# A change to a kernel

A Trainium2 kernel in raw Bass. Each change is traced through the code before it is run; then its result is given, and at the end why.

## The inputs

From the reference program:

~~~python
kernel_name = 'mk_decoder_postln_d4_seqx_r8_8aa329'
~~~

The reference program's inputs, by name, type and shape:

~~~text
x: float32 [4, 512, 128]
ctx_1024: float32 [4, 154, 128]
mask_BxS2_bf1: bool [4, 154]
mask_1x1xSxS2_bk0: bool [1, 1, 512, 154]
L0_attn_Wq: float32 [128, 128]
L0_attn_bq: float32 [128]
L0_attn_Wk: float32 [128, 128]
L0_attn_bk: float32 [128]
L0_attn_Wv: float32 [128, 128]
L0_attn_bv: float32 [128]
L0_attn_Wo: float32 [128, 128]
L0_attn_bo: float32 [128]
L0_xattn_w_q: float32 [128, 128]
L0_xattn_b_q: float32 [128]
L0_xattn_w_k: float32 [128, 128]
L0_xattn_b_k: float32 [128]
L0_xattn_w_v: float32 [128, 128]
L0_xattn_b_v: float32 [128]
L0_xattn_w_out: float32 [128, 128]
L0_xattn_b_out: float32 [128]
L0_ffn_w1: float32 [512, 128]
L0_ffn_conv_w: float32 [512, 1, 3]
L0_ffn_conv_b: float32 [512]
L0_ffn_w2: float32 [128, 512]
L1_attn_Wqkv: float32 [384, 128]
L1_attn_Wproj: float32 [128, 128]
L1_attn_bproj: float32 [128]
L1_xattn_Wq: float32 [128, 128]
L1_xattn_bq: float32 [128]
L1_xattn_Wk: float32 [128, 128]
L1_xattn_bk: float32 [128]
L1_xattn_Wv: float32 [128, 128]
L1_xattn_bv: float32 [128]
L1_xattn_Wo: float32 [128, 128]
L1_xattn_bo: float32 [128]
L1_ffn_router_w: float32 [128, 16]
L1_ffn_gate_w: float32 [16, 128, 128]
L1_ffn_up_w: float32 [16, 128, 128]
L1_ffn_down_w: float32 [16, 128, 128]
L2_attn_W_qkv: float32 [128, 384]
L2_attn_W_o: float32 [128, 128]
L2_xattn_Wq: float32 [8, 8]
L2_xattn_Wk: float32 [8, 8]
L2_xattn_Wv: float32 [8, 8]
L2_xattn_Wo: float32 [128, 128]
L2_xattn_bo: float32 [128]
L2_ffn_w1_w: float32 [512, 128]
L2_ffn_w1_s: float32 [512]
L2_ffn_w2_w: float32 [512, 128]
L2_ffn_w2_s: float32 [512]
L2_ffn_h1_w: float32 [512, 512]
L2_ffn_h1_s: float32 [512]
L2_ffn_h2_w: float32 [512, 512]
L2_ffn_h2_s: float32 [512]
L2_ffn_w3_w: float32 [128, 512]
L2_ffn_w3_s: float32 [128]
L3_attn_W: float32 [128, 128]
L3_attn_b: float32 [128]
L3_xattn_Wq: float32 [128, 128]
L3_xattn_bq: float32 [128]
L3_xattn_Wk: float32 [128, 128]
L3_xattn_bk: float32 [128]
L3_xattn_Wv: float32 [128, 128]
L3_xattn_bv: float32 [128]
L3_xattn_Wo: float32 [128, 128]
L3_xattn_bo: float32 [128]
L3_ffn_Wg: float32 [8, 128, 128]
L3_ffn_Wu: float32 [8, 128, 128]
L3_ffn_Wd: float32 [8, 128, 128]
L3_ffn_Wr: float32 [128, 8]
L3_ffn_temperature: float32 [1]
~~~

## The kernel

This version passes the check below. Parts that the changes do not touch are left out, as marked.

~~~python
from contextlib import ExitStack
from dataclasses import dataclass
import numpy as np
import concourse.bass as bass
from concourse import mybir
ALU = mybir.AluOpType
ACT = mybir.ActivationFunctionType
AX = mybir.AxisListType
F32 = mybir.dt.float32
BF16 = mybir.dt.bfloat16
U8 = mybir.dt.uint8
U32 = mybir.dt.uint32
B, S, D, H, DH = 4, 512, 128, 16, 8
KC, KP = 154, 160
REM = KC - 128
QT = S // 128
# ... lines 17 to 22 left out
HALF, HH = 64, H // 2
PIECE_ROWS = 6 * DH
ROW_MASK, ROW_M, ROW_END = 48, 51, 54
RUNS_Q = [(0, 3, 0), (3, 2, 0), (5, 1, 0)]
RUNS_K = [(0, 3, 0), (3, 2, 1), (5, 1, 2)]
PACK = [
    ("ident", 128), ("center", 128), ("mean", 128), ("eps", 1), ("zero", 1),
# ... lines 30 to 48 left out
NPACK = _at
WIDE = [("f2.w1", 512), ("f2.w2", 512), ("f2.h1", 2048), ("f2.h2", 2048), ("f2.w3", 512)]
WAT, _at = {}, 0
for _name, _width in WIDE:
    WAT[_name] = (_at, _width)
    _at += _width
NWIDE = _at
CONST = [("ident", 128), ("tri_qk", 128), ("tri_kq", 128), ("rep", 128), ("lower", 128), ("ones", 128),
         ("mq3", 320), ("mr3", 256), ("band", 1152)]
CAT, _at = {}, 0
for _name, _width in CONST:
# ... lines 60 to 65 stand in the diff
    cross: bool
    rope: bool
    causal: bool
    scale: float
    mask: str
LAYERS = [
    Cfg(name="L0a", cross=False, rope=True, causal=True, scale=1.0, mask=""),
    Cfg(name="L0x", cross=True, rope=False, causal=False, scale=8 ** -0.5, mask=""),
    Cfg(name="L1x", cross=True, rope=False, causal=False, scale=8 ** -0.5, mask="keys"),
    Cfg(name="L2a", cross=False, rope=True, causal=True, scale=1.0, mask=""),
    Cfg(name="L2x", cross=True, rope=False, causal=False, scale=8 ** -0.5, mask="full"),
    Cfg(name="L3x", cross=True, rope=False, causal=False, scale=8 ** -0.5, mask="causal"),
# ... lines 78 to 85 left out
BIAS_AT = {"L0a": 0, "L0x": 4, "L1x": 6, "L3x": 8}
def max_units(L):
    if L.cross:
        return [(b, i, min(3, HH * QT - i)) for i in range(0, HH * QT, 3) for b in range(2)]
    per_bank = {3: 1, 2: 1, 1: 2, 0: 4}
    return [(b, t * HH + h, per_bank[t]) for t in (3, 2, 1, 0) for h in range(0, HH, per_bank[t]) for b in range(2)]
def pair_units(L):
    if L.cross:
        out = []
        for gp in range(2):
            out.append(("rem", gp))
# ... lines 97 to 103 left out
def value_blocks(L):
    units = pair_units(L)
    out = []
    for n, u in enumerate(units):
        if u[0] == "keys" and u[3][-1] == 1:
            where = [n - 1, n] if len(u[3]) == 1 else [n, n]
            if L.cross:
                out.append((n, u[1], 0, True, True, where, units.index(("rem", u[1] // 2))))
            else:
                out.append((n, u[1], u[2], u[2] == 0, u[2] == QT - 1, where, None))
    return out
SETUP_DONE = 16
# ... lines 116 to 118 left out
for _li, _b in FRONTS:
    PAIR_BASE.append(PAIR_BASE[-1] + len(pair_units(LAYERS[_li])))
    BLOCK_BASE.append(BLOCK_BASE[-1] + len(value_blocks(LAYERS[_li])))
    SELECT_BASE.append(SELECT_BASE[-1] + (0 if LAYERS[_li].cross else len(pair_units(LAYERS[_li]))))
def operand_dmas(F):
    L = LAYERS[FRONTS[F][0]]
    return 12 + 2 * (L.mask == "keys" or (L.name == "L2a" and FRONTS[F][1] < 3))
# ... lines 126 to 132 left out
def plan(grp):
    items = []
    def at(pos, kind, F, i=0):
        items.append((pos, len(items), kind, F, i))
    for F, (li, b) in enumerate(FRONTS):
        if li not in GROUPS[grp]:
            continue
        L = LAYERS[li]
        names = projections(L)
        for i in range(len(names)):
            at(F - 1 + 0.04 + 0.03 * i, "project", F, i)
        at(F - 1 + 0.30, "load", F)
        units = max_units(L)
        for u in range(len(units)):
            at(F + 0.80 * u / len(units), "max", F, u)
        at(F + 0.81, "split", F)
        at(F + 0.84, "turn", F)
        pairs, step = pair_units(L), 0.98 / len(pair_units(L))
        lag = 1 if L.cross else 2
        for n in range(len(pairs)):
            at(F + 1.06 + step * n, "pair", F, n)
        for k, blk in enumerate(value_blocks(L)):
            done = F + 1.06 + step * (blk[0] + lag + 0.1)
            at(done, "value", F, k)
            if blk[4]:
                at(done + 0.02, "copy", F, blk[1])
                at(done + 0.06, "out", F, blk[1])
                if blk[1] == 3:
                    for j, kind in enumerate(("mix", "wo", "mean", "x")):
                        at(done + 0.14 + 0.08 * j, kind, F)
# ... lines 163 to 166 left out
for _plan in PLANS:
    for _kind, _F, _i in _plan:
        if _kind in ("project", "max", "turn", "out", "mix", "wo", "mean"):
            FILL[(_kind, _F, _i)] = len(FREED_AFTER)
            if _kind in ("turn", "mix", "mean") or (_kind == "project" and _i == len(projections(LAYERS[FRONTS[_F][0]])) - 1):
                _a += 1
                FREED_AFTER.append(("ring_freed_act", _a))
            else:
                _v += 1
                FREED_AFTER.append(("ring_freed_dve", _v))
# ... lines 177 to 185 left out
for _t in TAILS:
    MISC_BASE.append(MISC_BASE[-1] + (0 if _t[0] == "attn" else 3))
# ... lines 188 to 192 left out
def program(nc, d, out):
    with ExitStack() as ctx:
        def sb(name, shape, dt=F32):
            return ctx.enter_context(nc.sbuf_tensor(name, shape, dt))
        sems = {}
        def sem(name):
            if name not in sems:
                sems[name] = ctx.enter_context(nc.semaphore(name))
            return sems[name]
        pack = sb("pack", [128, NPACK])
        const = sb("const", [128, NCONST], BF16)
        XT = sb("XT", [128, B, S])
        CT = sb("CT", [128, B, KP])
        tables = sb("tables", [128, 4, S])
        QH = [sb(f"QH{i}", [128, HH * S], BF16) for i in range(3)]
        KH = [sb(f"KH{i}", [128, HH * S], BF16) for i in range(3)]
        VA = [sb(f"VA{i}", [128, QT, H, 32]) for i in range(3)]
        WORK = sb("WORK", [128, 21 * S])
        def part(at, n):
            return WORK[:, at * S:(at + n) * S]
        PB = part(0, 12).rearrange("p (n i s) -> p n i s", n=NSLOT, i=2)
        US = part(12, 4).rearrange("p (g s) -> p g s", g=4)
        TQ, TK, TRQ, TRK, RES = (part(16 + i, 1) for i in range(5))
        HQ, HK = sb("HQ", [128, 3, S], BF16), sb("HK", [128, 3, S], BF16)
        MX = sb("MX", [128, H * QT])
        MR = sb("MR", [128, H * QT])
        MP = sb("MP", [128, QT, 2, 3, HH], BF16)
        MT = sb("MT", [48, S], BF16)
        RD = sb("RD", [128, 4 * QT * 4])
        OK = [sb(f"OK{i}", [128, QT, D]) for i in range(2)]
        OT, YT, YC, SQ, RS = (sb(n, [128, S]) for n in ("OT", "YT", "YC", "SQ", "RS"))
        LV = SQ
        BO = sb("BO", [128, 7])
        MQ2 = sb("MQ2", [128, QT, KP], BF16)
        MT2 = sb("MT2", [128, S], BF16)
        MR2 = sb("MR2", [128, S], BF16)
        MU = sb("MU", [128, QT * KP], U8)
        MU2 = sb("MU2", [128, S], U8)
        MU3 = sb("MU3", [32, S], U8)
        MU4 = sb("MU4", [128, B * KP], U8)
        MF = sb("MF", [128, B, KP])
        MK = sb("MK", [3, HH, KP], BF16)
        MKF = sb("MKF", [3, KP])
        mconst = sb("mconst", [3, 1])
        ps = ctx.enter_context(nc.psum_tensor("ps", [128, 8, S], F32))
# ... lines 238 to 243 stand in the diff
        XQT = part(3, 1)
        HC, HS, HQT = (part(4 + 4 * i, 4).rearrange("p (c s) -> p c s", c=FC) for i in range(3))
        HR = part(16, 1)
        W0S, W0M, W0R = (part(17, 1)[:, 2 * i:2 * i + 2] for i in range(3))
        AM, SC, IV = (part(17, 1)[:, 8 * i + 8:8 * i + 16] for i in range(3))
        QKV1 = [part(i, 1)[:, 0:384].rearrange("p (w h e) -> p w h e", w=3, h=H) for i in range(2)]
        PR1, PV1 = ([part(2 + 8 * i + 4 * k, 4) for k in range(2)] for i in range(2))
        SC1 = [part(18, 1)[:, i * 256:(i + 1) * 256].rearrange("p (h g) -> p h g", h=H) for i in range(2)]
        MH1 = [part(19, 1)[:, 16 * i:16 * i + 16] for i in range(2)]
        RH1 = [part(19, 1)[:, 32 + 16 * i:48 + 16 * i] for i in range(2)]
        OH1 = [part(19, 1)[:, 128 + 128 * i:256 + 128 * i].rearrange("p (h e) -> p h e", h=H) for i in range(2)]
        OT1 = part(20, 1)
        EW = [part(0, 2)[:, i * 384:(i + 1) * 384] for i in range(2)]
        HID = [part(2 + i, 1) for i in range(2)]
        SG = [part(4 + i, 1) for i in range(2)]
        ACC = part(6, 4).rearrange("p (b t d) -> p b t d", b=B, t=QT)
        WC, E16 = (part(10, 1)[:, i * 256:(i + 1) * 256].rearrange("p (n e) -> p n e", e=NE) for i in range(2))
        OHF = part(11, 1).rearrange("p (n k e) -> p n k e", k=2, e=NE)
        OHB, OHS = (part(12, 1).bitcast(BF16)[:, i * 512:(i + 1) * 512].rearrange("p (n e) -> p n e", e=2 * NE)
                    for i in range(2))
        T8, I8F = (part(13, 1)[:, i * 128:(i + 1) * 128].rearrange("p (n e) -> p n e", e=8) for i in range(2))
        I8 = part(14, 1)[:, 0:128].bitcast(U32).rearrange("p (n e) -> p n e", e=8)
        RM = part(14, 1)[:, 128:144]
        R3 = [part(15, 1)[:, i * 128:(i + 1) * 128].rearrange("p (n e) -> p n e", e=NE3) for i in range(4)]
        WW = part(0, 11)
        SG2 = [part(11 + i, 1) for i in range(2)]
        G0, G1 = (part(13 + 4 * i, 4).rearrange("p (c s) -> p c s", c=FC) for i in range(2))
        FT3 = part(0, 1)
        FK3 = part(1, 1).rearrange("p (t d) -> p t d", t=QT)
        P3, PT3 = (part(2 + 4 * i, 4).rearrange("p (t s) -> p t s", t=QT) for i in range(2))
        M3, L3S, L3R = (part(10, 1)[:, i * 16:(i + 1) * 16] for i in range(3))
        OUT = part(0, 4).rearrange("p (b t d) -> p b t d", b=B, t=QT)
        def WWIDE(name, lo, n):
            return WW[:, WAT[name][0] + lo:WAT[name][0] + lo + n]
        def W(name, lo=0, n=None):
            a, w = AT[name]
            return pack[:, a + lo:a + (w if n is None else lo + n)]
        def C(name, lo=0, n=None):
            a, w = CAT[name]
            return const[:, a + lo:a + (w if n is None else lo + n)]
        RING, NRING, EXPB, UB, MISC = 0, 3, 3, 7, 7
        def keys_of(L):
# ... lines 286 to 291 stand in the diff
        def QROWS(F, b, rows):
            return QH[F % 3][HALF * b:HALF * b + rows, :].rearrange("p (h s) -> p h s", s=S)
        def KROWS(F, b, rows):
            nk = keys_of(LAYERS[FRONTS[F][0]])
            return KH[F % 3][HALF * b:HALF * b + rows, 0:HH * nk].rearrange("p (h s) -> p h s", s=nk)
        def scratch_of(F, which):
            nk = keys_of(LAYERS[FRONTS[F][0]]) if which else S
            return scratch[F % 2, which, 0:3 * D * nk].rearrange("(b a e h s) -> b a e h s", b=2, a=3, e=DH, h=HH)
        block = ctx.enter_context(nc.Block())
        def tail_x(stage_i, b):
            return stage_i - B + b + 1
# ... lines 303 to 310 left out
        def _(pe):
            filled = sem("ring_filled")
            def ring(kind, F, i=0):
                n = FILL[(kind, F, i)]
                if n >= NRING:
                    freed, count = FREED_AFTER[n - NRING]
                    pe.wait_ge(sem(freed), count)
                return ps[:, RING + n % NRING, :]
            def project(F, i):
# ... lines 320 to 324 left out
                src = CT[:, b, :] if L.cross and name[1] != "q" else XT[:, b, :]
                w = W(f"{L.name}.{name}") if name == "wv" else WROWS(L, i)
                bank = ring("project", F, i)
                if name != "wv":
                    mm = pe.matmul(bank[:, 0:src.shape[1]], w, src, start=True, stop=True)
                elif L.cross:
                    pe.matmul(bank[:, 0:128], src[:, 0:128], w, start=True, stop=True)
                    for j in range(4):
                        mm = pe.matmul(bank[32 * j:32 * j + 32, 128:256], src[:, 128:160], w, start=True, stop=True,
                                       skip_group_check=True)
                else:
                    for t in range(QT):
# ... lines 337 to 367 stand in the diff
                for t in range(QT):
                    mm = pe.transpose(bank[0:48, t * 128:t * 128 + 128], MP[:, t].rearrange("p b a h -> p (b a h)"),
                                      C("ident"))
                mm.then_inc(filled, 1)
            def score_pair(F, n):
                L = LAYERS[FRONTS[F][0]]
                N = PAIR_BASE[F] + n
                if n == 0:
                    pe.wait_ge(sem(f"maxima_loaded{F % 2}"), 32 * (F // 2 + 1))
                if N >= 2:
                    pe.wait_ge(sem("exp_done"), N - 1)
                bank = ps[:, EXPB + 2 * (N % 2):EXPB + 2 * (N % 2) + 2, :]
                u = pair_units(L)[n]
                qr, kr = ([rows(F, b, ROW_END) for b in range(2)] for rows in (QROWS, KROWS))
                masked = L.mask in ("full", "causal")
                if u[0] == "keys":
                    _, g, kt, jjs = u
                    q0 = 128 * kt if L.causal else 0
                    for i, jj in enumerate(jjs):
                        for b in range(2):
# ... lines 388 to 409 stand in the diff
                L = LAYERS[FRONTS[F][0]]
                V = VA[F % 3]
                last, g, kt, first, stops, where, rem = value_blocks(L)[k]
                if L.causal:
                    pe.wait_ge(sem("selected"), SELECT_BASE[F] + last + 1)
                else:
                    pe.wait_ge(sem("exp_done"), PAIR_BASE[F] + last + 1)
                if first and 4 * F + g >= 1:
                    pe.wait_ge(sem("outputs_copied"), 4 * F + g)
                q0 = 128 * kt if L.causal else 0
                for j in range(4):
                    jj, b = divmod(j, 2)
                    at = q0 if where[0] != where[1] else jj * (S - q0)
                    mm = pe.matmul(ps[32 * j:32 * j + 32, UB, q0:S], V[:, kt, 4 * g + j, :],
                                   PB[:, (PAIR_BASE[F] + where[jj]) % NSLOT, b, at:at + S - q0],
                                   start=first, stop=stops and rem is None, skip_group_check=True)
                if rem is not None:
                    slot = (PAIR_BASE[F] + rem) % NSLOT
                    for j in range(4):
                        jj, b = divmod(j, 2)
                        r = 32 * (2 * (g % 2) + jj)
                        mm = pe.matmul(ps[32 * j:32 * j + 32, UB, :], V[r:r + REM, 1, 4 * g + j, :],
                                       PB[r:r + REM, slot, b, :], start=False, stop=True,
                                       tile_position=(r, 32 * j), skip_group_check=True)
                mm.then_inc(sem("values_done"), 1)
            def turn_outputs(F, g):
                bank = ring("out", F, g)
                pe.wait_ge(sem("outputs_copied"), 4 * F + g + 1)
                for t in range(QT):
                    mm = pe.transpose(bank[:, t * 128:t * 128 + 128], US[:, g, t * 128:t * 128 + 128], W("ident"))
                mm.then_inc(filled, 1)
            def turn_back(F):
                bank = ring("mix", F)
                consumed(pe, "out", F, 3)
                for t in range(QT):
                    mm = pe.transpose(bank[:, t * 128:t * 128 + 128], OK[F % 2][:, t, :], W("ident"))
                mm.then_inc(filled, 1)
            def mix_outputs(F):
                bank = ring("wo", F)
# ... lines 449 to 452 left out
                pe.matmul(bank, W(f"{LAYERS[li].name}.wo"), OT[:], start=(F >= B), stop=True).then_inc(filled, 1)
            def mean_square(F):
                bank = ring("mean", F)
                pe.wait_ge(sem("squared"), TAIL_OF[("attn", F)] + 1)
                pe.matmul(bank, W("mean"), SQ[:], start=True, stop=True).then_inc(filled, 1)
# ... lines 458 to 461 left out
            def tail(T, stage):
                bank = ps[:, MISC, :]
                if stage == 6:
                    pe.wait_ge(sem("summed"), MISC_BASE[T] // 3 + 1)
                    mm = pe.matmul(bank, W("center"), YT[:], start=True, stop=True)
                else:
                    pe.wait_ge(sem("squared"), T + 1)
                    mm = pe.matmul(bank, W("mean"), SQ[:], start=True, stop=True)
                mm.then_inc(sem("misc_filled"), 1)
            def attention(grp):
# ... lines 472 to 479 stand in the diff
                        score_pair(F, i)
                    elif kind == "value":
                        value_block(F, i)
                    elif kind == "out":
                        turn_outputs(F, i)
                    elif kind == "mix":
                        turn_back(F)
                    elif kind == "wo":
                        mix_outputs(F)
                    elif kind == "mean":
# ... lines 490 to 495 left out
            def ffn0():
# ... lines 497 to 499 left out
                for b in range(B):
# ... lines 501 to 504 left out
                    for t in range(QT):
                        mm = pe.transpose(ps[:, 0, t * 128:t * 128 + 128], XT[:, b, t * 128:t * 128 + 128], W("ident"))
                    mm.then_inc(sem("x0_turned"), 1)
                    pe.wait_ge(sem("q0_rounded"), b + 1)
                    for t in range(QT):
                        mm = pe.transpose(ps[:, 1, t * 128:t * 128 + 128], XQ[:, t, :], W("ident"))
# ... lines 511 to 518 left out
                    for t in range(QT):
# ... lines 520 to 523 left out
                        for c in range(FC):
                            mm = pe.transpose(ps[:, 0, c * 128:c * 128 + 128], HS[:, c, t * 128:t * 128 + 128], W("ident"))
# ... lines 526 to 529 left out
                        for c in range(FC):
                            mm = pe.transpose(ps[:, 1, c * 128:c * 128 + 128], HR[:, c * 128:c * 128 + 128], W("ident"))
# ... lines 532 to 539 left out
            def heads1():
                all_x(STAGE_FIRST[("heads", 1)])
                def turn(n):
                    b, t = divmod(n, QT)
# ... lines 544 to 546 left out
                    pe.transpose(ps[:, 2 + b % 2, t * 128:t * 128 + 128], OH1[n % 2].rearrange("p h e -> p (h e)"),
                                 W("ident")).then_inc(sem("mixed1_turned"), 1)
# ... lines 549 to 553 left out
                for n in range(B * QT):
                    b, t = divmod(n, QT)
# ... lines 556 to 563 left out
            def routing(stage, ne, router, turned):
                all_x(STAGE_FIRST[("ffn", stage)])
                for n in range(B * QT):
                    b, t = divmod(n, QT)
                    mm = pe.matmul(ps[:, 6, n * ne:n * ne + ne], XT[:, b, t * 128:t * 128 + 128], W(router),
                                   start=True, stop=True, skip_group_check=True)
                mm.then_inc(sem(turned), 1)
            def ranks():
                pe.wait_ge(sem("onehots"), 1)
                for n in range(B * QT):
                    o = ps[:, 7, n * 2 * NE:n * 2 * NE + 2 * NE]
                    pe.wait_ge(sem("onehot_sums"), n + 1)
                    pe.matmul(o, C("lower"), OHB[:, n, :], start=(n == 0), stop=False, skip_group_check=True)
                    mm = pe.matmul(o, C("ones"), OHS[:, n, :], start=False, stop=True, skip_group_check=True)
                mm.then_inc(sem("ranked"), 1)
            def experts(stage, ne):
                pre = f"e{stage}"
                units = ne * B
                def down(n):
                    e, b = divmod(n, B)
# ... lines 584 to 586 left out
                    for t in range(QT):
                        mm = pe.matmul(ps[:, 4 + n % 2, t * 128:t * 128 + 128], HID[n % 2][:, t * 128:t * 128 + 128],
                                       EW[e % 2][:, 256:384], start=True, stop=True, skip_group_check=True)
                    mm.then_inc(sem(pre + "_down"), 1)
                for n in range(units):
                    e, b = divmod(n, B)
# ... lines 593 to 602 left out
                down(units - 1)
                for b in range(B):
                    T = TAIL_OF[(f"ffn{stage}", b)]
                    pe.wait_ge(sem(pre + "_added"), units - B + b + 1)
                    bank = misc(T)
                    for t in range(QT):
                        mm = pe.transpose(bank[:, t * 128:t * 128 + 128], ACC[:, b, t, :], W("ident"))
                    mm.then_inc(sem("misc_filled"), 1)
                    ffn_tail(f"ffn{stage}", b)
            def ffn2():
                all_x(STAGE_FIRST[("ffn", 2)])
                pe.wait_ge(sem("wide_loaded"), 16)
                for b in range(B):
# ... lines 616 to 623 left out
                    for l, name, src in ((0, "f2.h1", G0), (1, "f2.h2", G1)):
# ... lines 625 to 627 left out
                        for c in range(FC):
# ... lines 629 to 631 left out
                            for i in range(FC):
                                mm = pe.matmul(ps[:, 2 + k % 2, :], WWIDE(name, i * 512 + c * 128, 128), src[:, i, :],
# ... lines 634 to 642 left out
            def self3():
                all_x(STAGE_FIRST[("self3", 0)])
                for b in range(B):
# ... lines 646 to 648 left out
                    for t in range(QT):
                        mm = pe.matmul(ps[:, 1, t * 128:t * 128 + 128], XT[:, b, t * 128:t * 128 + 128], W("L3a.w"),
                                       start=True, stop=True, skip_group_check=True)
                    mm.then_inc(sem("f3_ready"), 1)
                    pe.wait_ge(sem("f3_copied"), 2 * b + 2)
                    for t in range(QT):
# ... lines 655 to 660 left out
                        for piece in range(3):
                            mm = pe.matmul(bank[:, lo * 128:hi * 128], C("ident"),
                                           C("band", piece * 384 + (lo - t + 1) * 128, (hi - lo) * 128),
                                           start=False, stop=(piece == 2))
                        mm.then_inc(sem("scores3"), 1)
                    for t in range(QT):
# ... lines 667 to 670 left out
                        for kt in range(QT):
                            mm = pe.transpose(ps[:, 4 + n % 2, kt * 128:kt * 128 + 128], P3[:, t, kt * 128:kt * 128 + 128],
                                              W("ident"))
# ... lines 674 to 683 left out
            pe.wait_ge(sem("setup"), SETUP_DONE)
            pe.wait_ge(sem("x_loaded"), 16)
            pe.wait_ge(sem("weights_arranged"), len(LAYERS) + 1)
            for name, at in BIAS_AT.items():
                n = 4 if name == "L0a" else 2
                pe.matmul(ps[:, MISC - 1, at:at + n], WP[:, 0:D], W(f"{name}.bq", 0, n), start=True, stop=True,
                          skip_group_check=True).then_inc(sem("biases_arranged"), 1)
            pe.wait_ge(sem("wo_centred"), len(LAYERS))
            for i, L in enumerate(LAYERS):
                bv = W(f"{L.name}.bv") if f"{L.name}.bv" in AT else W("zero")
                bo = W(f"{L.name}.bo") if f"{L.name}.bo" in AT else W("zero")
                pe.matmul(ps[:, MISC, i:i + 1], W(f"{L.name}.wo"), bv, start=True, stop=False)
                mm = pe.matmul(ps[:, MISC, i:i + 1], W("center"), bo, start=False, stop=True)
            mm.then_inc(sem("bias_ready"), 1)
# ... lines 698 to 703 stand in the diff
            attention(1)
            routing(1, NE, "f1.router", "logits1")
            ranks()
            experts(1, NE)
            attention(2)
            ffn2()
            self3()
            attention(3)
            routing(3, NE3, "f3.router", "logits3")
            experts(3, NE3)
            for b in range(B):
# ... lines 715 to 717 left out
                for t in range(QT):
                    mm = pe.transpose(ps[:, b, t * 128:t * 128 + 128], XT[:, b, t * 128:t * 128 + 128], W("ident"))
                mm.then_inc(sem("result_turned"), 1)
        @block.vector
        def _(dve):
# ... lines 723 to 727 left out
            filled, freed = sem("ring_filled"), sem("ring_freed_dve")
            def ring(kind, F, i=0):
                n = FILL[(kind, F, i)]
                dve.wait_ge(filled, n + 1)
                return ps[:, RING + n % NRING, :]
            def project(F, i):
# ... lines 734 to 740 left out
                at = BIAS_AT.get(L.name)
                bias = W("zero") if at is None else BROWS[:, at + i:at + i + 1]
                bank = ring("project", F, i)
# ... lines 744 to 747 left out
                        dve.wait_ge(sem("tables_loaded"), 32 if F < B else 64)
# ... lines 749 to 751 left out
                else:
                    nk = S if what == "q" else KP
# ... lines 754 to 756 left out
            def max_unit(F, u):
                L = LAYERS[FRONTS[F][0]]
                b, i0, cnt = max_units(L)[u]
                bank = ring("max", F, u)
                if L.cross:
                    src = bank[:, 0:cnt * KP].rearrange("p (c k) -> p c k", k=KP)[:, :, 0:KC]
                else:
                    w = 128 * (i0 // HH + 1)
                    src = bank[:, 0:cnt * w].rearrange("p (c k) -> p c k", k=w)
                dve.tensor_reduce(MX[:, 32 * b + i0:32 * b + i0 + cnt], src, AX.X, ALU.max, negate=True).then_inc(freed, 1)
            def split_maxima(F):
                consumed(dve, "max", F, len(max_units(LAYERS[FRONTS[F][0]])) - 1)
# ... lines 769 to 776 left out
            def normalise(F, g):
                o = ring("out", F, g).rearrange("p (t j r) -> p t j r", t=QT, j=4)
                rd = RD[:, 4 * QT * g:4 * QT * g + 4 * QT].rearrange("p (t j) -> p t j", t=QT)
                link(dve.reciprocal(rd, o[:, :, :, DH:DH + 1].rearrange("p t j r -> p t (j r)")))
                dst = OK[F % 2][:, :, 32 * g:32 * g + 32].rearrange("p t (j e) -> p t j e", j=4)
                dve.tensor_tensor(dst, o[:, :, :, 0:DH], rd.unsqueeze(3).broadcast_to([128, QT, 4, DH]), ALU.mult)\
                    .then_inc(freed, 1)
            def add_residual(F):
                li, b = FRONTS[F]
                bank = ring("wo", F)
# ... lines 787 to 799 left out
            def tail(T, stage, bias=None, scale=None):
# ... lines 801 to 810 left out
                elif stage == 6:
# ... lines 812 to 815 left out
            def attention(grp):
                for kind, F, i in PLANS[grp]:
                    if kind == "project":
                        project(F, i)
                    elif kind == "max":
                        max_unit(F, i)
                    elif kind == "split":
                        split_maxima(F)
                    elif kind == "out":
                        normalise(F, i)
                    elif kind == "wo":
                        add_residual(F)
                    elif kind == "x":
# ... lines 829 to 832 left out
            def scales(src, amax, scale, inv):
# ... lines 834 to 989 left out
            def experts(stage, ne):
                pre = f"e{stage}"
                units = ne * B
# ... lines 993 to 1048 left out
            dve.tensor_copy(const[:], WORK[:, 0:NCONST]).then_inc(sem("setup"), 1)
            for i in range(3):
                dve.memset(VA[i][:], 0.0).then_inc(sem("setup"), 1)
            dve.wait_ge(sem("setup"), SETUP_DONE)
            for i in range(3):
                dve.memset(VA[i][:, :, :, DH:DH + 1], 1.0).then_inc(sem("masks_ready"), 1)
# ... lines 1055 to 1069 left out
            dve.tensor_scalar(MQ2[:].rearrange("p t k -> p (t k)"), MU[:], 1.0, big, ALU.subtract, ALU.mult)\
                .then_inc(sem("masks_ready"), 1)
            dve.tensor_scalar(MT2[:], MU2[:], 1.0, big, ALU.subtract, ALU.mult).then_inc(sem("masks_ready"), 1)
            dve.memset(MR2[:], 0.0).then_inc(sem("mr2_clear"), 1)
            dve.wait_ge(sem("mr2_clear"), 1)
            dve.tensor_scalar(MR2[0:32, :], MU3[0:32, :], 1.0, big, ALU.subtract, ALU.mult).then_inc(sem("masks_ready"), 1)
            dve.wait_ge(sem("mask_keys_loaded"), 16)
            dve.tensor_copy(MF[:].rearrange("p b k -> p (b k)"), MU4[:]).then_inc(sem("mask_keys"), 1)
            dve.wait_ge(sem("setup"), SETUP_DONE)
# ... lines 1079 to 1094 left out
        def _(act):
# ... lines 1096 to 1100 left out
            filled, freed = sem("ring_filled"), sem("ring_freed_act")
            def ring(kind, F, i=0):
                n = FILL[(kind, F, i)]
                act.wait_ge(filled, n + 1)
                return ps[:, RING + n % NRING, :]
# ... lines 1106 to 1132 left out
            def copy_outputs(F, g):
# ... lines 1134 to 1136 left out
                if F:
                    act.wait_ge(filled, FILL[("out", F - 1, g)] + 1)
                act.activation(US[:, g, :], ps[:, UB, :], ACT.Copy).then_inc(sem("outputs_copied"), 1)
            def turn_back(F):
                bank = ring("mix", F)
                if F:
                    act.wait_ge(filled, FILL[("wo", F - 1, 0)] + 1)
# ... lines 1144 to 1243 left out
            def ffn2():
                for b in range(B):
# ... lines 1246 to 1251 left out
                    for l, dst, s in ((0, G1, "f2.sh1"), (1, G0, "f2.sh2")):
                        for c in range(FC):
# ... lines 1254 to 1259 left out
                            act.activation(dst[:, c, :], ps[:, 2 + k % 2, :], ACT.Gelu, scale=W(s, c, 1))\
# ... lines 1261 to 1282 left out
            def arrange(at, n, src):
                act.activation(WP[:, at * D:(at + n) * D].rearrange("p (n r h) -> p n r h", n=n, h=HH),
                               src.rearrange("p (n h r) -> p n r h", n=n, h=HH), ACT.Copy).then_inc(sem("weights_arranged"), 1)
            log_exp_tables()
            arrange(0, 1, W("ident"))
# ... lines 1288 to 1290 left out
            act.wait_ge(sem("setup"), SETUP_DONE)
# ... lines 1292 to 1309 left out
        def _(pool):
# ... lines 1311 to 1315 left out
            for i in range(3):
                for operand in (QH, KH):
                    for b in range(2):
                        pool.memset(operand[i][HALF * b + 32:HALF * b + 64, :], 1.0).then_inc(sem("setup"), 1)
            pool.wait_ge(sem("setup"), SETUP_DONE)
# ... lines 1321 to 1328 left out
            def split_operands(F):
# ... lines 1330 to 1340 left out
                if L.mask == "keys":
# ... lines 1342 to 1345 left out
                if L.mask == "keys":
# ... lines 1347 to 1350 left out
                    pool.tensor_copy(MK[:], MKF[:].unsqueeze(1).broadcast_to([3, HH, KP])).then_inc(sem("mask_rows"), 1)
            def select_causal(F, n):
                L = LAYERS[FRONTS[F][0]]
                if not L.causal:
# ... lines 1355 to 1367 left out
            def attention(grp):
                for kind, F, i in PLANS[grp]:
                    if kind == "load":
                        split_operands(F)
                    elif kind == "pair":
# ... lines 1373 to 1390 left out
        def _(sp):
            split = AT["split"][0]
            sp.dma_start(XT[:], d["xT"]).then_inc(sem("x_loaded"), 16)
            sp.dma_start(pack[:, 0:split], d["pack"][:, 0:split]).then_inc(sem("pack_loaded0"), 16)
            sp.dma_start(WORK[:, 0:NCONST], d["const"]).then_inc(sem("const_loaded"), 16)
            for b in range(2):
                sp.dma_start(tables[HALF * b:HALF * b + HALF], d["tables"][0:DH, 0:4, :].unsqueeze(1).broadcast_to([DH, HH, 4, S]))\
                    .then_inc(sem("tables_loaded"), 16)
            sp.dma_start(pack[:, split:NPACK], d["pack"][:, split:NPACK]).then_inc(sem("pack_loaded1"), 16)
            sp.dma_start(CT[:], d["cT"]).then_inc(sem("context_loaded"), 16)
            sp.dma_start(MU[:], d["mask_q"]).then_inc(sem("mask_loaded"), 16)
            sp.dma_start(MU2[:], d["mask_k"][0:128, :]).then_inc(sem("mask_loaded"), 16)
            sp.dma_start(MU3[0:32, :], d["mask_k"][128:160, :]).then_inc(sem("mask_loaded"), 16)
            sp.dma_start(mconst[:], d["mconst"]).then_inc(sem("mconst_loaded"), 16)
            sp.dma_start(MU4[:], d["mask_c"][0:1, :].broadcast_to([128, B * KP])).then_inc(sem("mask_keys_loaded"), 16)
            sp.wait_ge(sem("setup"), SETUP_DONE)
            for i in range(3):
# ... lines 1408 to 1413 stand in the diff
                par = F % 3
                loaded = sem(f"operands_loaded{par}")
                nk = keys_of(L)
                if F >= 2:
                    sp.wait_ge(sem(f"operands_loaded{(F - 2) % 3}"), operands_total(F - 2))
                sp.wait_ge(sem("queries_split"), F + 1)
                for b2 in range(2):
                    sp.dma_start(scratch_of(F, 0)[b2].rearrange("a e h s -> (e h) a s"), HQ[HALF * b2:HALF * b2 + HALF]).then_inc(sem("queries_written"), 16)
                sp.wait_ge(sem("keys_split"), F + 1)
                for b2 in range(2):
                    sp.dma_start(scratch_of(F, 1)[b2].rearrange("a e h s -> (e h) a s"), HK[HALF * b2:HALF * b2 + HALF, :, 0:nk])\
                        .then_inc(sem("keys_written"), 16)
                if F >= 3:
                    sp.wait_ge(sem("scores_ready"), PAIR_BASE[F - 2])
                else:
                    sp.wait_ge(sem("mask_rows_clear"), 16 * 6)
                for which, dst, runs, written in ((0, QH, RUNS_Q, "queries_written"), (1, KH, RUNS_K, "keys_written")):
                    sp.wait_ge(sem(written), 32 * (F + 1))
                    width = HH * (nk if which else S)
                    for slot, cnt, first in runs:
                        for b2 in range(2):
                            r = HALF * b2 + DH * slot
                            sp.dma_start(dst[par][r:r + DH * cnt, 0:width],
                                         scratch_of(F, which)[b2, first:first + cnt].rearrange("a e h s -> (a e) (h s)"))\
                                .then_inc(loaded, 16)
                for b2 in range(2):
                    r = HALF * b2 + ROW_MASK
                    if L.mask == "keys":
                        sp.wait_ge(sem("mask_rows"), b + 1)
                        sp.dma_start(KH[par][r:r + 3, 0:HH * KP], MK[:]).then_inc(loaded, 16)
                    elif L.name == "L2a" and b < 3:
                        sp.dma_start(KH[par][r:r + 3, :], d["zrow"][:, 0:HH, :]).then_inc(loaded, 16)
            def load_maxima(F):
                consumed(sp, "turn", F)
                for b in range(2):
                    r = HALF * b + ROW_M
                    sp.dma_start(QH[F % 3][r:r + 3, :], MT[24 * b:24 * b + 24, :]).then_inc(sem(f"maxima_loaded{F % 2}"), 16)
            def load_expert(stage, e, src):
                if e >= 2:
                    sp.wait_ge(sem(f"e{stage}_down"), B * (e - 1))
                sp.dma_start(EW[e % 2], src[e]).then_inc(sem(f"e{stage}_weights{e % 2}"), 16)
            def attention(grp):
                for kind, F, i in PLANS[grp]:
                    if kind == "load":
                        load_operands(F)
                    elif kind == "turn":
                        load_maxima(F)
            attention(0)
            sp.wait_ge(sem("x_done"), STAGE_FIRST[("ffn", 0)])
            for b in range(2):
                sp.dma_start(tables[HALF * b:HALF * b + HALF], d["tables"][0:DH, 4:8, :].unsqueeze(1).broadcast_to([DH, HH, 4, S]))\
                    .then_inc(sem("tables_loaded"), 16)
            attention(1)
            sp.wait_ge(sem("x_done"), STAGE_FIRST[("ffn", 1)])
# ... lines 1468 to 1470 left out
            sp.wait_ge(sem("x_done"), STAGE_FIRST[("ffn", 2)])
            sp.dma_start(WW, d["wide"]).then_inc(sem("wide_loaded"), 16)
            attention(3)
            sp.wait_ge(sem("x_done"), STAGE_FIRST[("ffn", 3)])
            for e in range(NE3):
                load_expert(3, e, d["experts3"])
            for b in range(B):
                sp.wait_ge(sem("result_ready"), b + 1)
                sp.dma_start(out[b].rearrange("(t p) d -> p t d", p=128), OUT[:, b, :, :]).then_inc(sem("stored"), 16)
            sp.wait_ge(sem("stored"), 16 * B)
            sp.wait_ge(sem("mconst_loaded"), 16)
def _constants():
    eye = np.eye(128, dtype=np.float32)
    r = np.arange(128)
    neg = np.float32(-1e30)
    c = {"ident": eye, "center": eye - np.float32(1 / 128), "mean": np.full((128, 128), 1 / 128, np.float32),
         "eps": np.full((128, 1), 1e-5, np.float32), "zero": np.zeros((128, 1), np.float32),
         "iota": np.tile(np.arange(NE, dtype=np.float32), (128, 1))}
    q, k = r[:, None], r[None, :]
    rep = np.zeros((128, 128), np.float32)
    for j in range(4):
        rep[np.arange(32), 32 * j + np.arange(32)] = 1
    mq3 = np.zeros((128, 2, KP), np.float32)
    for t in range(2):
        mq3[:, t, :] = np.where(np.arange(KP)[None, :] > 128 * t + q, neg, 0)
    mr3 = np.zeros((128, 256), np.float32)
    mr3[0:32] = np.where(128 + np.arange(32)[:, None] > np.arange(256)[None, :], neg, 0)
    dist = np.abs(np.arange(384)[None, :] - 128 - q)
    left = np.where(dist < 10, (dist - 10) * 0.01, 0).astype(np.float32)
    band = np.zeros((128, 3, 384), np.float32)
    for i in range(3):
        band[:, i] = (left.view(np.uint32) & np.uint32(0xFFFF0000)).view(np.float32)
        left = left - band[:, i]
    bf = {"ident": eye, "tri_qk": np.where(k > q, neg, 0), "tri_kq": np.where(q > k, neg, 0), "rep": rep,
          "lower": (q < k).astype(np.float32), "ones": np.ones((128, 128), np.float32),
          "mq3": mq3.reshape(128, 320), "mr3": mr3, "band": band.reshape(128, 1152)}
    const = np.concatenate([np.asarray(bf[n], np.float32) for n, _ in CONST], 1)
# ... lines 1508 to 1522 left out
    for i in range(3):
        pieces.append((np.array([left], np.float32).view(np.uint32) & np.uint32(0xFFFF0000)).view(np.float32)[0])
        left = np.float32(left - pieces[-1])
    return c, const, tables, np.array(pieces, np.float32).reshape(3, 1)
def kernel(**inputs):
# ... lines 1528 to 1530 left out
    c, const, tables, mconst = _constants()
# ... lines 1532 to 1575 left out
    def by_rows(w):
        o, i = w.shape
# ... lines 1578 to 1580 left out
    ctx = np.zeros((B, KP, D), np.float32)
# ... lines 1582 to 1603 left out
~~~

## The check

Each version is built for the chip and then run in the instruction-level simulator with its race detector on. The run must end, and the outputs must be finite and agree with the reference within bounds. A version can fail by a data race, a semaphore race, a deadlock, NaN or inf, wrong values, a read of memory that it has not written, or a refusal by the build. The simulator fills memory that was never written with NaN and refuses most reads of bytes that still belong to an earlier tile. The race detector takes semaphore waits and drains, with what follows from them, as order. Queue order serves between TensorE's matmuls and transposes, except in the row-tile case below; on another engine it does not order a compute instruction's write after an earlier compute instruction's read, whatever the distance. It also counts as data races, when nothing orders them, two engines on one PSUM bank and 32-partition quadrant, reads included; two matmuls from different row tiles of one tiling mode into one bank and quadrant; and two Pool instructions in which different Q7 cores both read or both write the same 16 partitions, the cores being counted from each operand's start partition. A wait on an engine's compute instruction covers its earlier compute instructions. Most reads of SBUF or PSUM bytes last written under another tensor's name are refused, padding included.

## Change 1, to the kernel above

~~~diff
--- before.py
+++ after.py
@@ -60,6 +60,7 @@
     CAT[_name] = (_at, _width)
     _at += _width
 NCONST = _at
+NMASK = CAT["band"][0]
 @dataclass
 class Cfg:
     name: str
@@ -238,6 +239,9 @@
         WM = sb("WM", [128, 8])
         WP = sb("WP", [128, ROWS_TOTAL * D])
         BROWS = sb("BROWS", [128, 10])
+        CS = sb("CS", [128, NMASK], BF16)
+        MQ2S = sb("MQ2S", [128, QT, KP], BF16)
+        MT2S = sb("MT2S", [128, S], BF16)
         scratch = nc.dram_tensor("scratch", (2, 2, 3 * D * S), BF16, kind="Internal").ap()
         WQ1, WQ2 = part(0, 1), part(1, 1)
         XQ = part(2, 1).rearrange("p (t d) -> p t d", t=QT)
@@ -286,6 +290,21 @@
             return KP if L.cross else S
         def WROWS(L, i):
             return WP[:, (ROWS_AT[L.name] + i) * D:(ROWS_AT[L.name] + i + 1) * D]
+        def mask_parts(b, mask, at, n):
+            h = slice(HALF * b, HALF * b + HALF)
+            if mask == "full_qk":
+                rows = MQ2[h].rearrange("p t k -> p (t k)"), MQ2S[h].rearrange("p t k -> p (t k)")
+            elif mask == "full_kq":
+                rows = MT2[h], MT2S[h]
+            else:
+                rows = const[h, CAT[mask][0]:], CS[h, CAT[mask][0]:]
+            eye = CAT["ident"][0]
+            return ((const[h, eye:eye + 128], rows[0][:, at:at + n]), (CS[h, eye:eye + 128], rows[1][:, at:at + n]))
+        def tail_mask(b, mask):
+            h = slice(HALF * b, HALF * b + HALF)
+            c = (const, CS)[b]
+            lhsT = c[h, CAT["rep"][0]:CAT["rep"][0] + 128]
+            return (lhsT, MR2[h]) if mask == "full" else (lhsT, c[h, CAT["mr3"][0]:CAT["mr3"][0] + 256])
         def consumed(eng, kind, F, i=0):
             freed, count = FREED_AFTER[FILL[(kind, F, i)]]
             eng.wait_ge(sem(freed), count)
@@ -337,31 +356,40 @@
                         mm = pe.matmul(bank[:, t * 128:t * 128 + 128], src[:, t * 128:t * 128 + 128], w,
                                        start=True, stop=True, skip_group_check=True)
                 mm.then_inc(filled, 1)
-            def max_unit(F, u):
+            def max_units_of(F, u):
                 L = LAYERS[FRONTS[F][0]]
                 if u == 0:
                     pe.wait_ge(sem(f"operands_loaded{F % 3}"), operands_total(F))
-                b, i0, cnt = max_units(L)[u]
+                units = max_units(L)[u:u + 2]
+                cnt = units[0][2]
                 rows = ROW_M if L.mask == "keys" else ROW_MASK
-                qr, kr = QROWS(F, b, rows), KROWS(F, b, rows)
-                bank = ring("max", F, u)
+                qr, kr = ([f(F, b, rows) for b in range(2)] for f in (QROWS, KROWS))
+                banks = [ring("max", F, u), ring("max", F, u + 1)]
+                width = KC if L.cross else 128 * (units[0][1] // HH + 1)
+                pitch = KP if L.cross else width
+                masks = []
                 for c in range(cnt):
-                    t, h = divmod(i0 + c, HH)
-                    q = qr[:, h, t * 128:t * 128 + 128]
-                    if L.cross:
-                        o = bank[:, c * KP:c * KP + KC]
-                        masked = L.mask == "full" or (L.mask == "causal" and t < 2)
-                        mm = pe.matmul(o, q, kr[:, h, 0:KC], start=True, stop=not masked, skip_group_check=True)
-                        if masked:
-                            m = MQ2[:, t, 0:KC] if L.mask == "full" else C("mq3", t * KP, KC)
-                            mm = pe.matmul(o, C("ident"), m, start=False, stop=True, skip_group_check=True)
-                    else:
-                        w = 128 * (t + 1)
-                        o = bank[:, c * w:c * w + w]
-                        mm = pe.matmul(o, q, kr[:, h, 0:w], start=True, stop=False, skip_group_check=True)
-                        mm = pe.matmul(o[:, w - 128:w], C("ident"), C("tri_qk"), start=False, stop=True,
-                                       skip_group_check=True)
-                mm.then_inc(filled, 1)
+                    t = (units[0][1] + c) // HH
+                    if L.mask == "full":
+                        masks.append(("full_qk", c * pitch, t * KP, KC))
+                    elif L.mask == "causal" and t < 2:
+                        masks.append(("mq3", c * pitch, t * KP, KC))
+                    elif L.causal:
+                        masks.append(("tri_qk", c * pitch + width - 128, 0, 128))
+                mms = [None, None]
+                for c in range(cnt):
+                    t, h = divmod(units[0][1] + c, HH)
+                    for b in range(2):
+                        mms[b] = pe.matmul(banks[b][:, c * pitch:c * pitch + width], qr[b][:, h, t * 128:t * 128 + 128],
+                                           kr[b][:, h, 0:width], start=(c == 0), stop=not masks, skip_group_check=True)
+                for part in range(2):
+                    for mask, o, at, n in masks:
+                        for b in range(2):
+                            lhsT, rhs = mask_parts(b, mask, at, n)[part]
+                            mms[b] = pe.matmul(banks[b][:, o:o + n], lhsT, rhs, start=False, stop=(part == 1),
+                                               skip_group_check=True)
+                for b in range(2):
+                    mms[b].then_inc(filled, 1)
             def turn_maxima(F):
                 bank = ring("turn", F).bitcast(BF16)
                 pe.wait_ge(sem("maxima_split"), F + 1)
@@ -388,22 +416,22 @@
                             mm = pe.matmul(bank[:, b, q0 * (len(jjs) == 1) + i * (S - q0):][:, 0:S - q0],
                                            kr[b][:, 2 * g + jj, kt * 128:kt * 128 + 128], qr[b][:, 2 * g + jj, q0:S],
                                            start=True, stop=not masked, skip_group_check=True)
-                    for b in range(2):
-                        if L.mask == "full":
-                            mm = pe.matmul(bank[:, b, :], C("ident"), MT2[:], start=False, stop=True, skip_group_check=True)
-                        elif L.mask == "causal":
-                            mm = pe.matmul(bank[:, b, 0:128], C("ident"), C("tri_kq"), start=False, stop=True,
-                                           skip_group_check=True)
+                    if masked:
+                        mask, n = ("full_kq", S) if L.mask == "full" else ("tri_kq", 128)
+                        for part in range(2):
+                            for b in range(2):
+                                lhsT, rhs = mask_parts(b, mask, 0, n)[part]
+                                mm = pe.matmul(bank[:, b, 0:n], lhsT, rhs, start=False, stop=(part == 1),
+                                               skip_group_check=True)
                 else:
                     for r in range(4):
                         for b in range(2):
                             mm = pe.matmul(bank[32 * r:32 * r + 32, b, :], kr[b][:, 4 * u[1] + r, 128:160],
                                            qr[b][:, 4 * u[1] + r, :], start=True, stop=not masked, skip_group_check=True)
-                    for b in range(2):
-                        if L.mask == "full":
-                            mm = pe.matmul(bank[:, b, :], C("rep"), MR2[:], start=False, stop=True, skip_group_check=True)
-                        elif L.mask == "causal":
-                            mm = pe.matmul(bank[:, b, 0:256], C("rep"), C("mr3"), start=False, stop=True,
+                    if masked:
+                        for b in range(2):
+                            lhsT, rhs = tail_mask(b, L.mask)
+                            mm = pe.matmul(bank[:, b, 0:rhs.shape[1]], lhsT, rhs, start=False, stop=True,
                                            skip_group_check=True)
                 mm.then_inc(sem("scores_ready"), 1)
             def value_block(F, k):
@@ -472,8 +500,8 @@
                 for kind, F, i in PLANS[grp]:
                     if kind == "project":
                         project(F, i)
-                    elif kind == "max":
-                        max_unit(F, i)
+                    elif kind == "max" and i % 2 == 0:
+                        max_units_of(F, i)
                     elif kind == "turn":
                         turn_maxima(F)
                     elif kind == "pair":
@@ -698,6 +726,7 @@
             pe.wait_ge(sem("bias_done"), 1)
             pe.wait_ge(sem("context_loaded"), 16)
             pe.wait_ge(sem("masks_ready"), 6)
+            pe.wait_ge(sem("halves_swapped"), 16 * 7)
             attention(0)
             ffn0()
             heads1()
@@ -1408,6 +1437,14 @@
                 for b in range(2):
                     sp.dma_start(KH[i][HALF * b + ROW_MASK:HALF * b + ROW_M, :], d["zrow"][:, 0:HH, :])\
                         .then_inc(sem("mask_rows_clear"), 16)
+            for dst, src, ready, n in ((CS[:], const[:, 0:NMASK], "setup", SETUP_DONE),
+                                       (MQ2S[:].rearrange("p t k -> p (t k)"), MQ2[:].rearrange("p t k -> p (t k)"), "masks_ready", 6),
+                                       (MT2S[:], MT2[:], "masks_ready", 6)):
+                sp.wait_ge(sem(ready), n)
+                for b in range(2):
+                    sp.dma_start(dst[HALF * b:HALF * b + HALF], src[HALF - HALF * b:2 * HALF - HALF * b])\
+                        .then_inc(sem("halves_swapped"), 16)
+            sp.dma_start(MR2[HALF:HALF + 32, :], MR2[0:32, :]).then_inc(sem("halves_swapped"), 16)
             def load_operands(F):
                 li, b = FRONTS[F]
                 L = LAYERS[li]
~~~

### Trace

1. The diff in order.
   - `NMASK = CAT["band"][0]`: 6·128 + 320 + 256 = 1344 columns.
   - New SBUF tensors: `CS` [128, 1344] bf16, `MQ2S` [128, 4, 160] bf16, `MT2S` [128, 512] bf16.
   - `mask_parts` and `tail_mask` choose 64-row operands by half `b`.
   - `max_unit` becomes `max_units_of`, which fills units u and u+1 together: two ring banks, two `ring_filled` increments.
   - `score_pair` masks use the half operands, in banks `EXPB + 2*(N%2) + b`.
   - PE `attention` calls the max code only for even `i`.
   - PE waits `halves_swapped` ≥ 112.
   - SP issues seven DMAs into `CS`, `MQ2S`, `MT2S` and `MR2[64:96]`.

2. Swapped halves: does each DMA fetch the other half? For b=0, `dst[0:64]` takes `src[64:128]`; for b=1, `dst[64:128]` takes `src[0:64]`. Three tensors times two, plus `MR2`, is 7 DMAs, 7·16 = 112, equal to the PE wait. Only the full total is used. `CS` reads `const` after `setup` ≥ SETUP_DONE, and the `const` copy increments `setup`. `MQ2S` and `MT2S` wait `masks_ready` ≥ 6: three VA memsets plus MQ2, MT2 and MR2 make 6. The `MR2` DMA follows that wait on the same queue, and the memset of `MR2` is ordered through `mr2_clear`. Every byte of the new names is written before PE's wait. Closed.

3. Mask arithmetic. For bank b, part 0 contracts `const` ident rows 64b..64b+63 with the mask's same rows. Part 1 contracts `CS` ident rows of that physical half with the same rows of the mask's swapped copy (`MQ2S` or `MT2S` for the full masks, `CS` for the others); these hold the other half of both ident and mask. Together they give the full identity product. For `tail_mask` with b=1, `CS[64:128]` holds rep rows 0..63, and `MR2[64:96]` holds the copy of `MR2[0:32]`; `MR2[96:128]` is zero and rep rows 32..63 are zero. For "causal", `CS` mr3 comes from the same rows 0..63. Values hold. Slices stop at n columns, within 1344.

4. Row tiles: can two row tiles meet in one bank and quadrant? Scores of half b start at partition 64b with up to 54 rows, and the masks use 64 rows at 64b. Both go to bank b, so each bank sees one row tile per filling. The Trainium skill's PSUM page says different row tiles may not access one bank and quadrant together; here the halves use separate banks. Reuse of a ring bank by the other half goes through a `freed` wait, and reuse of an EXPB bank through `exp_done`. Closed.

5. Accumulation flags in `max_units_of`: `start=(c == 0)`, later c with start False. The same PSUM page says the first flagged matmul clears the whole bank on its quadrants, and a later unflagged one overwrites where the bit is clear. The columns c·pitch are disjoint: for a cross layer 3·160 = 480 with width 154, for causal t=1, 2·256 = 512. Masks then add where bits are set. With no mask, `stop=True`. Closed.

6. Pairing: are u and u+1 the two halves of one block? `max_units` has b innermost, so even u is b=0, odd u is b=1, with equal i and cnt. Counts are even: cross 11·2 = 22; causal 16+16+8+4 = 44. Closed.

7. Ring order: does PE still fill in the order of `FILL`? `FILL[(kind, F, i)] = len(FREED_AFTER)` numbers fillings in plan order, and each max unit is still its own plan item at `F + 0.80 * u / len(units)`. `max` and `project` are both ring kinds. The sort inside `plan` is in left-out lines; the positions and the index in each tuple show items meant to be ordered by pos.

8. First trip, F=0, layer L0a causal, 44 units, spacing 0.01818. u=0 at 0, u=1 at 0.0182, u=2 at 0.0364, u=3 at 0.0545. For F=1 the first projection is at `F - 1 + 0.04` = 0.04. This falls between u=2 and u=3. With P projections for F=0, the numbers are u0 = P, u1 = P+1, u2 = P+2, project(1,0) = P+3, u3 = P+4. Later projections at 0.07 and 0.10 fall between pairs (u=3/4, u=5/6). A cross front has spacing 0.0364, where the next front's 0.10 lies between u=2 (0.0727) and u=3 (0.1091).

9. PE at plan item u=2: `ring("max", 0, 2)` waits for the freeing of filling P-1, and `ring("max", 0, 3)` for P+1 (u1). Both can arrive, so there is no deadlock here. It then writes both banks and increments `filled` to P+3 and P+4. Only afterwards does it reach project(1,0): `ring` with n = P+3 waits for the freeing of P (u0), already done, and the matmul goes into bank (P+3)%3.

10. DVE at the same place goes in plan order: u2 waits `filled` ≥ P+3, then `project` does `dve.wait_ge(filled, n + 1)` with n = P+3, that is P+4. Before the change, the fourth count was the projection's own increment. Now u3's increment supplies it, so the DVE reads bank (P+3)%3 while the projection's matmul into it is issued later on PE. Does another wait close it? PE's wait covers u0's reduction only, not this DVE read; DVE's wait covers PE up to u3. The `tables_loaded` wait concerns a DMA. Nothing orders the PE write with the DVE read in either direction: same bank, all quadrants. If the read comes first it sees u0's old scores.

11. Could a deadlock come earlier? It needs two ring items between u and u+1, so that u+1 waits on the freeing of u, whose increment follows both fillings. At this first interleaving there is one item only. Later fronts add `out`, `mix`, `wo` and `mean`, so a hang there is possible, but it comes later.

12. Remaining: the loop variable `part` shadows the helper only inside functions that do not call it. SBUF growth is 2688 + 1280 + 1024 = 4992 bytes per partition; the base total cannot be formed because NPACK is left out. The new operands are SBUF bf16 at partitions 0 or 64, which TensorE takes.

13. Forecast: the mask split is sound, but the paired fill runs ahead of the plan's ring numbering. The earliest fault is the unordered PE write and DVE read of the projection bank in the first attention group, present on every schedule given plan order by position. Wrong values and a later hang rank behind it. A data race is expected.

Verdict before the run: it fails with a data race (chance of passing: 10 in 100).

### Result

The version failed with a data race.

~~~text
PsumBankConflict: PSUM bank conflict (core 0): DVE READ(ps) and the earlier PE WRITE(ps) both use PSUM bank 2, partitions 0-31, and nothing orders them: the earlier instruction is PE instruction #37 and engine DVE is only synchronized with PE instructions through #36.
Prior Instruction I-108 :  PE Matmult wait:S[ring_freed_dve]>=5 out=[dt.float32@ps_set+1024:[[4096, 128], [1, 512]]] in=[dt.float32@XT_set+512:[[2048, 128], [1, 512]], dt.float32@WP_set+128:[[2176, 128], [1, 128]]] start_tensor_calc=True stop_tensor_calc=True tile_size=(128, 128) tile_position=(0, 0)  update:S[ring_filled]++1
Current Instruction I-10465 : DVE TensorScalarPtr wait:S[tables_loaded]>=32 out=[dt.float32@WORK_set+8192:[[10752, 128], [1, 512]]] in=[dt.float32@ps_set+1024:[[4096, 128], [1, 512]], dt.float32@BROWS_set:[[10, 128], [1, 1]], dt.float32@tables_set:[[2048, 128], [1, 512]]] op0=AluOpType.add reverse0=False op1=AluOpType.mult reverse1=False apply_transpose=False is_tensor_scalar_addr=False is_scalar_tensor_tensor=True is_tensor_tensor_scan=False negate_second_output=False  update:S[ring_freed_dve]++1
~~~

## Trying a fix

Step 10 found it: I-108 is the projection matmul into bank 2, whose wait `ring_freed_dve` >= 5 covers u0's reduction. DVE I-10465 reads bank 2 after a `ring_filled` count that u3 supplied, so it is synchronized only through PE #36, not #37.

~~~diff
--- before.py
+++ after.py
@@ -146,5 +146,5 @@
         units = max_units(L)
         for u in range(len(units)):
-            at(F + 0.80 * u / len(units), "max", F, u)
+            at(F + 0.80 * (u - u % 2) / len(units), "max", F, u)
         at(F + 0.81, "split", F)
         at(F + 0.84, "turn", F)
~~~

Both units of a pair get one position and consecutive item indices, so with the likely sort by position and index no item parts them. `FILL`, PE and DVE then share one order, and PE's early wait for filling n-2 concerns only earlier work, which also removes the hang of step 11. Tensors and counts stay as they are. The left-out sort and a later fault hidden behind this race remain the risks. Chance of passing: 86 in 100.

The patched version passed the check.

The pass confirms that one order for PE, DVE and `FILL` suffices; it was not run on a chip. The patch cures the fault and keeps the paired fill. It gives up only the odd unit's own plan position: a projection or any other plan item that fell between two units now follows both. That the sort goes by position, then index, is a guess at left-out lines, and the forecast says so. Making each pair one plan item would be another place to mend.

## Why change 1 failed

The deciding rule comes from the code: `ring_filled` only counts, and does not tell fillings apart, so `dve.wait_ge(filled, n + 1)` names filling n only while PE fills in the order of `FILL`. Before the change PE took one unit per plan item, which kept that order.

A chip run could go wrong too: DVE could read unit 0's old scores, and the Trainium skill's PSUM page says a TensorE write overlapping such a read raises a collision error and returns wrong data.

The trace in hindsight. Steps 8 and 10 decided it, and both hold. The printed wait for `ring_freed_dve` >= 5 fits five projections: the last is freed through `ring_freed_act`, so the other four and u0 make 5. Then step 10's P+3 and P+4 become 8 and 9, and bank (P+3)%3 is 2, as printed. Step 7 rested on the left-out sort, as it said; the instructions named in the message agree with plan order. The result settles which access fails first. The hang that step 11 held possible was not seen; with equal positions no ring item should come between the two units. The mask halves and the seven swap DMAs stand unchanged in the patched version, so the simulator accepts them.

To carry over. When one engine merges or reorders fills of a ring whose slots are numbered from a shared plan and signalled by one counting semaphore, check that its issue order still equals the numbering wherever another ring item falls between the merged ones.
